# A change to a kernel

A Trainium2 kernel in raw Bass. Each change is traced through the code before it is run; then its result is given, and at the end why.

## The inputs

From the reference program:

~~~python
kernel_name = 'mk_dlrm_tower_d1_rec_r8_455df3'
~~~

The reference program's inputs, by name, type and shape:

~~~text
dense_ctx: float32 [2048, 16]
ids: int32 [2048, 27]
tbl_0: float32 [1000, 128]
tbl_1: float32 [1250, 128]
tbl_2: float32 [125000, 128]
tbl_3: float32 [1250, 128]
tbl_4: float32 [1250, 128]
tbl_5: float32 [1000, 128]
tbl_6: float32 [12500, 128]
tbl_7: float32 [12500, 128]
tbl_8: float32 [1000, 128]
tbl_9: float32 [1250, 128]
tbl_10: float32 [1250, 128]
tbl_11: float32 [12500, 128]
tbl_12: float32 [1000, 128]
tbl_13: float32 [1250, 128]
tbl_14: float32 [1000, 128]
tbl_15: float32 [1000, 128]
tbl_16: float32 [1250, 128]
tbl_17: float32 [1000, 128]
tbl_18: float32 [1250, 128]
tbl_19: float32 [12500, 128]
tbl_20: float32 [1250, 128]
tbl_21: float32 [1000, 128]
tbl_22: float32 [12500, 128]
tbl_23: float32 [12500, 128]
tbl_24: float32 [12500, 128]
tbl_25: float32 [12500, 128]
tbl_26: float32 [1250, 128]
W_top1: float32 [367, 512]
b_top1: float32 [512]
W_top2: float32 [512, 256]
b_top2: float32 [256]
W_top3: float32 [256, 1]
~~~

## The kernel

This version passes the check below. Lines that stand in the diff are not repeated here, as marked.

~~~python
import concourse.bass as bass
from concourse import mybir
from contextlib import ExitStack
# ... lines 4 to 14 stand in the diff
CR = 125
CHUNKS = [TABLE_ROWS[f] // CR for f in HOT]
FROM = [sum(CHUNKS[:h]) for h in range(NH + 1)]
NCH = FROM[NH]
CH = max(CHUNKS)
KINDS = sorted(set(CHUNKS))
CR0 = 112
NDIST = (NF - 1) // 2
JC = 9
KC = NF // JC
KP = JC * NDIST
ND = 16
D0 = P - KP
D1 = ND - D0
KROWS = [P, KP + D1 + 1, KP]
H1, H2 = 512, 256
# ... lines 31 to 52 stand in the diff
def dlrm_tower(nc, x):
    fp32, f32r, i32 = mybir.dt.float32, mybir.dt.float32r, mybir.dt.int32
    ALU = mybir.AluOpType
    ACT = mybir.ActivationFunctionType
    with ExitStack() as ctx:
        def sb(name, shape, dt=fp32):
            return ctx.enter_context(nc.sbuf_tensor(name, shape, dt))
        def ps(name, shape):
            return ctx.enter_context(nc.psum_tensor(name, shape, fp32))
        def sem(name):
            return ctx.enter_context(nc.semaphore(name))
# ... lines 64 to 76 stand in the diff
        w3 = sb("w3", [P, M2])
        b2 = sb("b2", [P, M2])
# ... lines 79 to 90 stand in the diff
        ps_h2 = ps("ps_h2", [P, 4, P])
        last_h1 = [ps_hot[0][:, 0:P], ps_hot[1][:, 0:P], ps_tr[0][:, 0, :], ps_tr[1][:, 0, :]]
        last_h2 = [ps_dot[0][:, 0:P // 32, :].rearrange("p g i -> p (g i)"), ps_h1[:, 0, :]]
        cold_ids_ready = [sem(f"cold_ids_ready{part}") for part in range(2)]
        hot_ids_ready = [sem(f"hot_ids_ready{i}") for i in range(NI)]
        raw_ready = [sem(f"raw_ready{h}") for h in range(NH)]
        w1_ready = sem("w1_ready")
        w2_ready = sem("w2_ready")
        w3_ready = sem("w3_ready")
        b2_ready = sem("b2_ready")
        dense_ready = [sem(f"dense_ready{i}") for i in range(2)]
        row_number_ready = sem("row_number_ready")
        ident_zero = sem("ident_zero")
        ident_ready = sem("ident_ready")
        cleared = sem("cleared")
        hi_ready = sem("hi_ready")
# ... lines 107 to 115 stand in the diff
        dots_stored = [sem(f"dots_stored{i}") for i in range(2)]
        z_ready = [sem(f"z_ready{i}") for i in range(2)]
        l1_done = sem("l1_done")
        h1_ready = sem("h1_ready")
        l2_done = sem("l2_done")
        h2_ready = sem("h2_ready")
        l3_done = sem("l3_done")
        l1_part_done = sem("l1_part_done")
        h1_part_ready = sem("h1_part_ready")
        l2_part_done = sem("l2_part_done")
# ... lines 126 to 182 stand in the diff
                    sp.dma_start(w1[0:k, c, :], x["w1"][at:at + k, :]).then_inc(w1_ready, 16)
# ... lines 184 to 244 stand in the diff
                      allow_small_or_imprecise_dtypes=True).then_inc(row_number_ready, 1)
            pool.iota(row_number[:, 1, :], pattern=[[1, CH]], base=0, channel_multiplier=KINDS[1],
                      allow_small_or_imprecise_dtypes=True).then_inc(row_number_ready, 1)
            pool.memset(ident[:, :], 0.0).then_inc(ident_zero, 1)
# ... lines 249 to 510 stand in the diff
    from concourse.bass_utils import run_bass_kernel_spmd
    nc = bacc.Bacc("TRN2", target_bir_lowering=False, num_devices=1)
    ids = np.ascontiguousarray(inputs["ids"])
    w1 = np.ascontiguousarray(inputs["W_top1"])
    npairs = NF * NDIST
    order = pair_rows()
# ... lines 517 to 523 stand in the diff
        "b1": np.ascontiguousarray(inputs["b_top1"]),
        "w2": np.ascontiguousarray(inputs["W_top2"]),
        "b2": np.ascontiguousarray(inputs["b_top2"]),
        "w3": np.ascontiguousarray(inputs["W_top3"]),
    }
    for f in range(NF):
        arrays[f"tbl_{f}"] = np.ascontiguousarray(inputs[f"tbl_{f}"])
    x = {name: nc.dram_tensor(f"in_{name}", a.shape, mybir.dt.from_np(a.dtype), kind="ExternalInput").ap()
         for name, a in arrays.items()}
    x["cold"] = [x[f"tbl_{f}"] for f in COLD]
    x["hot"] = [x[f"tbl_{f}"] for f in HOT]
    x["y"] = nc.dram_tensor("out_y", (BATCH, 1), mybir.dt.float32, kind="ExternalOutput").ap()
    dlrm_tower(nc, x)
    r = run_bass_kernel_spmd(nc, [{f"in_{name}": a for name, a in arrays.items()}], core_ids=[0])
    return r.results[0]["out_y"]
~~~

## The check

Each version is built for the chip and then run in the instruction-level simulator with its race detector on. The run must end, and the outputs must be finite and agree with the reference within bounds. A version can fail by a data race, a semaphore race, a deadlock, NaN or inf, wrong values, a read of memory that it has not written, or a refusal by the build. The simulator fills memory that was never written with NaN and refuses most reads of bytes that still belong to an earlier tile.

## Change 1, to the kernel above

~~~diff
--- before.py
+++ after.py
@@ -4,11 +4,11 @@
 P = 128
 BATCH = 2048
 NF = 27
-ST = 4
-NS = BATCH // (ST * P)
+NT = BATCH // P
+NU = NT // 2
 TABLE_ROWS = [1000, 1250, 125000, 1250, 1250, 1000, 12500, 12500, 1000, 1250, 1250, 12500, 1000, 1250, 1000, 1000,
               1250, 1000, 1250, 12500, 1250, 1000, 12500, 12500, 12500, 12500, 1250]
-HOT = [f for f in range(NF) if TABLE_ROWS[f] == 1000] + [26, 20]
+HOT = [f for f in range(NF) if TABLE_ROWS[f] == 1000] + [26, 20, 18]
 COLD = [f for f in range(NF) if f not in HOT]
 SLOTS = COLD + HOT
 NH, NC = len(HOT), len(COLD)
@@ -31,22 +31,31 @@
 M1, M2 = H1 // P, H2 // P
 SG = 32
 HG = SG // 2
-IW = NF + NDIST
+RP = NF - 1
+SR = NF * RP + 1 + NDIST
 TG = 4
 NG = -(-NC // TG)
-BACK = 3
-PART_ROWS = [TG * BACK, NC - TG * BACK]
-NI = 4
-NO = 4
+HALF = 2 * P
+NR = 4
+NI = 10
+NO = 8
 NB = 4
-LAG1 = 2
-LAG2 = 3
-assert ST == 4 and LAG1 < LAG2 < ST and NCH % NO == 0 and NH % 2 == 0
+SHARE = NCH // 2
+DONE = [SHARE * s // 47 for s in (6, 12, 18, 24, 28, 33, 39, 47)]
+TR, PRODUCTS, LAYER1, LAYER2, LAYER3 = 0, 4, 5, 6, 7
+LEAD = 4
+assert NCH % 2 == 0 and NG == 4 and LEAD < NO
 def pair_rows():
     rows = []
     for j in range(NF):
         for d in range(1, NDIST + 1):
-            a, b = SLOTS[j], SLOTS[(j + d) % NF]
+            if j + d < NF:
+                of = j, j + d
+            elif j < NF - 1:
+                of = j + 1, j + d - RP
+            else:
+                of = 0, NDIST + d
+            a, b = SLOTS[of[0]], SLOTS[of[1]]
             hi, lo = max(a, b), min(a, b)
             rows.append(hi * (hi - 1) // 2 + lo)
     return rows
@@ -64,13 +73,13 @@
         eT = sb("eT", [P, 2, P, NF + NH])
         table_hi = sb("table_hi", [CR, NCH, P], f32r)
         table_lo = sb("table_lo", [CR, NCH, P], f32r)
-        rows = [sb(f"rows{t}", [P, NC, P]) for t in range(ST)]
-        hot_ids = [sb(f"hot_ids{i}", [P, ST * P], i32) for i in range(NI)]
-        onehot = sb("onehot", [CR, NO, ST * P], f32r)
+        rows = [sb(f"rows{r}", [P, NC, P]) for r in range(NR)]
+        hot_ids = [sb(f"hot_ids{i}", [P, HALF], i32) for i in range(NI)]
+        onehot = sb("onehot", [CR, NO, HALF], f32r)
         row_number = sb("row_number", [P, len(KINDS), CH])
-        cold_ids = sb("cold_ids", [P, NS * ST, NC], i32)
+        cold_ids = sb("cold_ids", [P, NT, NC], i32)
         ident = sb("ident", [P, P])
-        dots = [sb(f"dots{i}", [P, IW, SG]) for i in range(2)]
+        dots = sb("dots", [P, 2, NF, SG])
         zT = [sb(f"zT{i}", [P, KC, P]) for i in range(2)]
         w1 = sb("w1", [P, KC, H1])
         w2 = sb("w2", [P, M1, H2])
@@ -79,12 +88,12 @@
         h1 = sb("h1", [P, M1, P])
         h2 = sb("h2", [P, M2, P])
         y = sb("y", [1, P])
-        raw = sb("raw", [CR, CH * P])
-        places = [dots[0][0:CR, :, :].rearrange("p i g -> p (i g)"), dots[1][0:CR, :, :].rearrange("p i g -> p (i g)"),
-                  w2[0:CR, :, :].rearrange("p c n -> p (c n)"), raw[:, :]]
+        places = [rows[NR - 1][0:CR, :, :].rearrange("p f d -> p (f d)"),
+                  dots[0:CR, :, :, :].rearrange("p i j g -> p (i j g)"),
+                  w1[0:CR, :, :].rearrange("p c n -> p (c n)"), w2[0:CR, :, :].rearrange("p c n -> p (c n)")]
         staging = [places[h % NB][:, 0:CHUNKS[h] * P].rearrange("p (c d) -> p c d", d=P) for h in range(NH)]
-        scratch = [nc.dram_tensor(f"dots_scratch{i}", (SG, IW, P), fp32, kind="Internal").ap() for i in range(2)]
-        ps_hot = [ps(f"ps_hot{i}", [P, ST * P]) for i in range(2)]
+        scratch = [nc.dram_tensor(f"dots_scratch{i}", (SR, P), fp32, kind="Internal").ap() for i in range(2)]
+        ps_hot = [ps(f"ps_hot{i}", [P, 2 * HALF]) for i in range(2)]
         ps_tr = [ps(f"ps_tr{i}", [P, TG, P]) for i in range(2)]
         ps_dot = [ps(f"ps_dot{i}", [P, HG, 32]) for i in range(2)]
         ps_h1 = ps("ps_h1", [P, M1, P])
@@ -107,9 +116,9 @@
         lo_ready = sem("lo_ready")
         onehot_ready = sem("onehot_ready")
         onehot_used = sem("onehot_used")
-        hot_read = [sem(f"hot_read{i}") for i in range(2)]
-        rows_ready = [[sem(f"rows_ready{t}_{part}") for part in range(2)] for t in range(ST)]
-        transposed = [sem(f"transposed{t}") for t in range(ST)]
+        hot_read = sem("hot_read")
+        rows_ready = [[sem(f"rows_ready{r}_{g}") for g in range(NG)] for r in range(NR)]
+        transposed = sem("transposed")
         tr_read = [sem(f"tr_read{i}") for i in range(2)]
         dot_done = [sem(f"dot_done{i}") for i in range(2)]
         dot_read = [sem(f"dot_read{i}") for i in range(2)]
@@ -126,57 +135,66 @@
         h2_part_ready = sem("h2_part_ready")
         y_ready = sem("y_ready")
         y_stored = sem("y_stored")
-        sync_waited = sem("sync_waited")
         block = ctx.enter_context(nc.Block())
-        def tile(n, t):
-            return ST * n + t
-        def uses(n, t):
-            return (ST // 2) * n + t // 2
-        def column0(t):
-            return NH * (t // 2)
-        def landed(n, part):
-            return 16 * PART_ROWS[part] * (n + 1)
-        def tr_pair(t, g):
-            return (NG * t + g) % 2
-        def bank_uses(n, t, g):
-            return (NG * ST // 2) * n + (NG * t + g) // 2
-        def banks_through(n, t, pair):
-            return (NG * ST // 2) * n + (NG * (t + 1) + 1 - pair) // 2
-        def hot_uses(n, h):
-            return (NH // 2) * n + h // 2
-        def ids_uses(n, h):
-            return len(range(h % NI, NH, NI)) * n + h // NI
+        LAST = NT - 1
+        def hot_column(u):
+            return (NH + NC) * (u % 2)
+        def column0(k):
+            return NH * (k // 2 % 2)
+        def pieces(k):
+            return [(0, NC, NH), (NC, NH, 0)] if k // 2 % 2 == 0 else [(0, NF, 0)]
         def chunks(h):
             return range(FROM[h], FROM[h + 1])
         def in_table(table, h):
             return table[:, FROM[h]:FROM[h + 1]]
-        def behind(n, t, lag):
-            return (n, t - lag) if t >= lag else (n - 1, ST + t - lag)
-        LAST = [(NS - 1, t) for t in range(ST)]
+        def table_of(c):
+            return next(h for h in range(NH) if c < FROM[h + 1])
+        def chunks_before(k, s):
+            of = NCH * (k // 2 + 1) + SHARE * (k % 2) + (DONE[s - 1] if s else 0)
+            return min(of, NCH * NU)
         def group(g):
             return range(TG * g, min(TG * g + TG, NC))
+        def chunks_through(e):
+            return NCH * (e // NH) + FROM[e % NH + 1]
+        def uses(k):
+            return k // 2
         def load_table(engine, h):
             of = x["hot"][h].rearrange("(p c) d -> p c d", p=CR)
             for at in (slice(0, CR0), slice(CR0, CR)):
                 engine.dma_start(staging[h][at], of[at]).then_inc(raw_ready[h], 16)
-        def store_dots(engine, i, groups):
+        def copy_products(copy, k, q):
+            for slot, count, row in pieces(k):
+                last = copy(dots[:, k % 2, slot:slot + count, HG * q:HG * q + HG],
+                            ps_dot[q][:, :, row:row + count].rearrange("p g i -> p i g"))
+            return last
+        def stored(k):
+            return 16 * sum(4 * len(pieces(j)) + 1 for j in range(k % 2, k, 2))
+        def store_dots(engine, k, groups):
             for s in groups:
-                engine.dma_start(scratch[i][:, :, SG * s:SG * s + SG], dots[i][SG * s:SG * s + SG, :, :])\
-                  .then_inc(dots_stored[i], 16)
+                for slot, count, row in pieces(k):
+                    to = scratch[k % 2][1 + RP * slot:1 + RP * (slot + count), SG * s:SG * s + SG]
+                    at = SG * s + row
+                    engine.dma_start(to.rearrange("(j i) g -> j i g", i=RP), dots[at:at + count, k % 2, 1:NF, :])                      .then_inc(dots_stored[k % 2], 16)
+        def store_first_slot(engine, k):
+            to = scratch[k % 2][1 + NF * RP:SR, :].rearrange("i (s g) -> s i g", g=SG)
+            at = pieces(k)[0][2]
+            engine.dma_start(to, dots[at:P:SG, k % 2, NF - NDIST:NF, :]).then_inc(dots_stored[k % 2], 16)
         @block.sync
         def _(sp):
-            def wait(signal, count):
-                sp.wait_ge(signal, count)
-                sp.sem_inc(sync_waited, 1)
-            def load_hot_ids(n, h):
-                ids = x["hot_ids"][h:h + 1, bass.ds(n * (ST * P), ST * P)].rearrange("a s -> (a s)")
-                sp.dma_start(hot_ids[h % NI][:, :], ids.partition_broadcast(P))\
-                  .then_inc(hot_ids_ready[h % NI], 16)
-            def store_y(n, t):
-                wait(y_ready, tile(n, t) + 1)
-                sp.dma_start(x["y"][bass.ds(tile(n, t) * P, P), :].rearrange("s o -> o s"), y[0:1, :])\
-                  .then_inc(y_stored, 16)
+            def load_hot_ids(e):
+                u, h = e // NH, e % NH
+                if e >= NI:
+                    sp.wait_ge(onehot_ready, chunks_through(e - NI))
+                ids = x["hot_ids"][h:h + 1, HALF * u:HALF * u + HALF].rearrange("a s -> (a s)")
+                sp.dma_start(hot_ids[e % NI][:, :], ids.partition_broadcast(P)).then_inc(hot_ids_ready[e % NI], 16)
+            def store_y(k):
+                sp.wait_ge(y_ready, k + 1)
+                sp.dma_start(x["y"][P * k:P * k + P, :].rearrange("s o -> o s"), y[0:1, :]).then_inc(y_stored, 16)
             def load_weights():
+                with nc.allow_non_contiguous_dma(reason="256 weights onto the partitions, once"):
+                    sp.dma_start(w3[:, :], x["w3"].rearrange("(m p) o -> p (m o)", p=P)).then_inc(w3_ready, 16)
+                    sp.dma_start(b2[:, :], x["b2"].rearrange("(m p) -> p m", p=P)).then_inc(b2_ready, 16)
+                sp.wait_ge(lo_ready, max(range(2, NH, NB)) + 1)
                 at = 0
                 for c in range(KC):
                     k = KROWS[c] - (c == 1)
@@ -184,61 +202,54 @@
                     at += k
                 bias_row = w1[KROWS[1] - 1:KROWS[1], 1, :]
                 sp.dma_start(bias_row, x["b1"].rearrange("(a n) -> a n", a=1)).then_inc(w1_ready, 16)
-                with nc.allow_non_contiguous_dma(reason="256 weights onto the partitions, once"):
-                    sp.dma_start(w3[:, :], x["w3"].rearrange("(m p) o -> p (m o)", p=P)).then_inc(w3_ready, 16)
-                    sp.dma_start(b2[:, :], x["b2"].rearrange("(m p) -> p m", p=P)).then_inc(b2_ready, 16)
-                sp.wait_ge(lo_ready, max(range(2, NH, NB)) + 1)
+                sp.wait_ge(lo_ready, max(range(3, NH, NB)) + 1)
                 sp.dma_start(w2[:, :, :], x["w2"].rearrange("(c p) n -> p c n", p=P)).then_inc(w2_ready, 16)
                 sp.wait_ge(cleared, 4)
-            def supertile(n, first=False, final=False):
-                for h in range(NI, NH):
-                    if first:
-                        sp.wait_ge(lo_ready, h - NB + 1)
-                        load_table(sp, h)
-                    wait(onehot_ready, NCH * n + FROM[h - NI + 1])
-                    load_hot_ids(n, h)
-                if first:
-                    load_weights()
-                if not final:
-                    wait(onehot_ready, NCH * (n + 1))
-                for t in range(ST):
-                    i = t % 2
-                    end = final and t == ST - 1
-                    samples = bass.ds(tile(n, t) * P, P)
-                    wait(z_ready[i], 16 * KC * uses(n, t))
-                    wait(dot_read[0], tile(n, t) + 1)
-                    wait(dot_read[1], tile(n, t) + 1)
-                    store_dots(sp, i, range(2) if end else range(4))
-                    if not (first and t == 0):
-                        wait(l1_done, tile(n, t) - 1)
-                    sp.dma_start(zT[i][KP:P, 0, :], x["dense"][0:D0, samples]).then_inc(dense_ready[i], 16)
-                    sp.dma_start(zT[i][KP:KP + D1, 1, :], x["dense"][D0:ND, samples]).then_inc(dense_ready[i], 16)
-                    if not (first and t < LAG2 or end):
-                        store_y(*behind(n, t, LAG2))
-                    if not final:
-                        load_hot_ids(n + 1, t)
-                    wait(dots_stored[i], 64 * (uses(n, t) + 1))
-                    for c in range(KC):
-                        pairs = bass.AP(scratch[i].tensor, (JC * c * IW + JC * c + 1) * P,
-                                        [[(IW + 1) * P, JC], [P, NDIST], [1, P]])
-                        sp.dma_start(zT[i][0:KP, c, :], pairs).then_inc(z_ready[i], 16)
-            sp.dma_start(cold_ids[:, 0:ST, :], x["cold_ids"][:, 0:ST, :]).then_inc(cold_ids_ready[0], 16)
-            load_hot_ids(0, 0)
+            sp.dma_start(cold_ids[:, 0:NR, :], x["cold_ids"][:, 0:NR, :]).then_inc(cold_ids_ready[0], 16)
+            load_hot_ids(0)
             load_table(sp, 0)
-            load_hot_ids(0, 1)
+            load_hot_ids(1)
             load_table(sp, 2)
-            load_hot_ids(0, 2)
-            load_hot_ids(0, 3)
-            sp.dma_start(cold_ids[:, ST:, :], x["cold_ids"][:, ST:, :]).then_inc(cold_ids_ready[1], 16)
-            supertile(0, first=True)
-            with sp.Fori(1, NS - 1) as n:
-                supertile(n)
-            supertile(NS - 1, final=True)
-            for n, t in LAST[ST - LAG2 - 1:]:
-                store_y(n, t)
-            sp.wait_ge(y_stored, 16 * ST * NS)
+            load_hot_ids(2)
+            load_hot_ids(3)
+            sp.dma_start(cold_ids[:, NR:, :], x["cold_ids"][:, NR:, :]).then_inc(cold_ids_ready[1], 16)
+            for h in range(NB, NH):
+                sp.wait_ge(lo_ready, h - NB + 1)
+                load_table(sp, h)
+                if h < NI:
+                    load_hot_ids(h)
+            load_weights()
+            loaded = NI
+            for k in range(NT):
+                i = k % 2
+                free = [e for e in range(loaded, NH * NU) if chunks_through(e - NI) <= chunks_before(k, PRODUCTS)]
+                for e in free[0:len(free) // 2]:
+                    load_hot_ids(e)
+                if k >= 2:
+                    sp.wait_ge(z_ready[i], 16 * KC * uses(k))
+                sp.wait_ge(dot_read[0], k + 1)
+                sp.wait_ge(dot_read[1], k + 1)
+                store_dots(sp, k, range(2) if k == LAST else range(4))
+                store_first_slot(sp, k)
+                if k >= 2:
+                    sp.wait_ge(l1_done, k - 1)
+                samples = slice(P * k, P * k + P)
+                sp.dma_start(zT[i][KP:P, 0, :], x["dense"][0:D0, samples]).then_inc(dense_ready[i], 16)
+                sp.dma_start(zT[i][KP:KP + D1, 1, :], x["dense"][D0:ND, samples]).then_inc(dense_ready[i], 16)
+                sp.wait_ge(dots_stored[i], stored(k + 2))
+                for c in range(KC):
+                    pairs = bass.AP(scratch[i].tensor, (JC * c * (RP + 1) + 1) * P,
+                                    [[(RP + 1) * P, JC], [P, NDIST], [1, P]])
+                    sp.dma_start(zT[i][0:KP, c, :], pairs).then_inc(z_ready[i], 16)
+                for e in free[len(free) // 2:]:
+                    load_hot_ids(e)
+                loaded += len(free)
+                if k:
+                    store_y(k - 1)
+            store_y(LAST)
+            sp.wait_ge(y_stored, 16 * NT)
             for i in range(2):
-                sp.wait_ge(dots_stored[i], 64 * (ST // 2) * NS)
+                sp.wait_ge(dots_stored[i], stored(NT + i))
         @block.gpsimd
         def _(pool):
             pool.iota(row_number[:, 0, :], pattern=[[1, CH]], base=0, channel_multiplier=KINDS[0],
@@ -249,262 +260,256 @@
             pool.wait_ge(ident_zero, 1)
             pool.affine_select(out=ident[:, :], in_=ident[:, :], compare_op=ALU.not_equal, fill=1.0, base=0,
                                pattern=[[-1, P]], channel_multiplier=1).then_inc(ident_ready, 1)
-            for k in range(NS * ST):
-                n, t = k // ST, k % ST
-                if k in (0, ST):
-                    pool.wait_ge(cold_ids_ready[k // ST], 16)
-                if n:
-                    pool.wait_ge(transposed[t], NG * n)
-                for f in range(NC):
-                    pool.indirect_dma_start(
-                        out=rows[t][:, f, :], out_offset=None, in_=x["cold"][f][:, :],
-                        in_offset=bass.IndirectOffsetOnAxis(ap=cold_ids[:, k, f:f + 1], axis=0),
-                    ).then_inc(rows_ready[t][f // (TG * BACK)], 16)
+            for k in range(NT):
+                if k in (0, NR):
+                    pool.wait_ge(cold_ids_ready[k // NR], 16)
+                if k == NR - 1:
+                    pool.wait_ge(lo_ready, max(range(0, NH, NB)) + 1)
+                for g in range(NG):
+                    if k >= NR:
+                        pool.wait_ge(transposed, NG * (k - NR) + g + 1)
+                    for f in group(g):
+                        pool.indirect_dma_start(
+                            out=rows[k % NR][:, f, :], out_offset=None, in_=x["cold"][f][:, :],
+                            in_offset=bass.IndirectOffsetOnAxis(ap=cold_ids[:, k, f:f + 1], axis=0),
+                        ).then_inc(rows_ready[k % NR][g], 16)
         @block.vector
         def _(dve):
             def split_low(h):
                 dve.wait_ge(hi_ready, h + 1)
                 dve.tensor_tensor(in_table(table_lo, h), staging[h], in_table(table_hi, h), ALU.subtract)\
                    .then_inc(lo_ready, 1)
-            def supertile(n, first=False):
-                for h in range(NH):
-                    if first:
-                        split_low(h)
-                    dve.wait_ge(hot_ids_ready[h % NI], 16 * (ids_uses(n, h) + 1))
-                    for c in chunks(h):
-                        if not (first and c < NO):
-                            dve.wait_ge(onehot_used, NCH * n + c - NO + 1)
-                        k = c - FROM[h]
-                        row = row_number[0:CR, KINDS.index(CHUNKS[h]), k:k + 1]
-                        dve.tensor_scalar(onehot[:, c % NO, :], hot_ids[h % NI][0:CR, :], row, None,
-                                          ALU.is_equal).then_inc(onehot_ready, 1)
-                for t in range(ST):
-                    i = t % 2
-                    for g in range(NG):
-                        if tr_pair(t, g) == 1:
-                            f = group(g)
-                            dve.wait_ge(transposed[t], NG * n + g + 1)
-                            if not (first and t == 0):
-                                dve.wait_ge(dot_done[0], tile(n, t) - 1)
-                                dve.wait_ge(dot_done[1], tile(n, t) - 1)
-                            at = column0(t) + f[0]
-                            dve.tensor_copy(eT[:, i, :, at:at + len(f)],
-                                            ps_tr[1][:, 0:len(f), :].rearrange("d f s -> d s f"))\
-                               .then_inc(tr_read[1], 1)
-                    dve.wait_ge(dot_done[0], tile(n, t) + 1)
-                    dve.wait_ge(dots_stored[i], 64 * uses(n, t))
-                    dve.tensor_copy(dots[i][:, 0:NF, 0:HG], ps_dot[0][:, :, 0:NF].rearrange("p g i -> p i g"))
-                    dve.tensor_copy(dots[i][:, NF:IW, 0:HG], ps_dot[0][:, :, 0:NDIST].rearrange("p g i -> p i g"))\
-                       .then_inc(dot_read[0], 1)
+            def onehots(start, stop):
+                for n in range(start, stop):
+                    u, c = n // NCH, n % NCH
+                    h = table_of(c)
+                    e = NH * u + h
+                    if c == FROM[h] or n == start:
+                        dve.wait_ge(hot_ids_ready[e % NI], 16 * (e // NI + 1))
+                    if n >= NO:
+                        dve.wait_ge(onehot_used, n - NO + 1)
+                    row = row_number[0:CR, KINDS.index(CHUNKS[h]), c - FROM[h]:c - FROM[h] + 1]
+                    dve.tensor_scalar(onehot[:, n % NO, :], hot_ids[e % NI][0:CR, :], row, None, ALU.is_equal)\
+                       .then_inc(onehot_ready, 1)
+            def transposed_out(k, g):
+                f = group(g)
+                dve.wait_ge(transposed, NG * k + g + 1)
+                if k >= 2:
+                    dve.wait_ge(dot_done[0], k - 1)
+                    dve.wait_ge(dot_done[1], k - 1)
+                at = NH + f[0]
+                dve.tensor_copy(eT[:, k % 2, :, at:at + len(f)],
+                                ps_tr[1][:, 0:len(f), :].rearrange("d f s -> d s f")).then_inc(tr_read[1], 1)
             for i in range(2):
                 dve.memset(zT[i][96:P, 1, :], 1.0).then_inc(cleared, 1)
             for q in range(2):
                 dve.memset(ps_dot[q][:, :, :], 0.0).then_inc(cleared, 1)
             dve.wait_ge(row_number_ready, 2)
-            supertile(0, first=True)
-            with dve.Fori(1, NS) as n:
-                supertile(n)
+            for h in range(NH):
+                split_low(h)
+                onehots(FROM[h], FROM[h + 1])
+            made = NCH
+            for k in range(NT):
+                for g in (1, 3):
+                    upto = max(made, min(chunks_before(k, TR + g) + LEAD, NCH * NU))
+                    onehots(made, upto)
+                    made = upto
+                    transposed_out(k, g)
+                upto = max(made, min(chunks_before(k, LAYER1) + LEAD, NCH * NU))
+                onehots(made, upto)
+                made = upto
+                dve.wait_ge(dot_done[0], k + 1)
+                if k >= 2:
+                    dve.wait_ge(dots_stored[k % 2], stored(k))
+                copy_products(dve.tensor_copy, k, 0).then_inc(dot_read[0], 1)
         @block.scalar
         def _(act):
             def split_high(h):
                 act.wait_ge(raw_ready[h], 32)
                 act.copy(in_table(table_hi, h), staging[h]).then_inc(hi_ready, 1)
-            def hidden1(n, t):
-                act.wait_ge(l1_done, tile(n, t) + 1)
+            def looked_up(e):
+                u, h = e // NH, e % NH
+                act.wait_ge(onehot_used, chunks_through(e))
+                if u >= 2:
+                    act.wait_ge(dot_done[0], 2 * u - 2)
+                    act.wait_ge(dot_done[1], 2 * u - 2)
+                at = hot_column(u) + h
+                act.copy(eT[:, :, :, at], ps_hot[e % 2][:, 0:HALF].rearrange("d (i s) -> d i s", i=2))\
+                   .then_inc(hot_read, 1)
+            def lookups_out(k, s):
+                for e in range(NH * (k // 2 + 1), min(NH * (k // 2 + 2), NH * NU)):
+                    if chunks_before(k, s) < chunks_through(e) <= chunks_before(k, s + 1):
+                        looked_up(e)
+            def hidden1(k):
+                act.wait_ge(l1_done, k + 1)
                 act.activation(h1[:, :, :], ps_h1[:, :, :], ACT.Relu).then_inc(h1_ready, 1)
-            def hidden2(n, t):
-                act.wait_ge(l2_done, tile(n, t) + 1)
+            def hidden2(k):
+                act.wait_ge(l2_done, k + 1)
                 for m in range(M2):
                     act.activation(h2[:, m, :], ps_h2[:, m, :], ACT.Relu, bias=b2[:, m:m + 1]).then_inc(h2_ready, 1)
-            def output(n, t):
-                act.wait_ge(l3_done, tile(n, t) + 1)
-                act.wait_ge(y_stored, 16 * tile(n, t))
+            def output(k):
+                act.wait_ge(l3_done, k + 1)
+                if k:
+                    act.wait_ge(y_stored, 16 * k)
                 act.copy(y[0:1, :], ps_h2[0:1, M2, :]).then_inc(y_ready, 1)
-            def products_out(n, t):
-                i = t % 2
-                act.wait_ge(dot_done[1], tile(n, t) + 1)
-                act.wait_ge(dots_stored[i], 64 * uses(n, t))
-                act.copy(dots[i][:, 0:NF, HG:SG], ps_dot[1][:, :, 0:NF].rearrange("p g i -> p i g"))
-                act.copy(dots[i][:, NF:IW, HG:SG], ps_dot[1][:, :, 0:NDIST].rearrange("p g i -> p i g"))\
-                   .then_inc(dot_read[1], 1)
-            def transposed_out(n, t, g, first):
+            def transposed_out(k, g):
                 f = group(g)
-                act.wait_ge(transposed[t], NG * n + g + 1)
-                if not (first and t == 0):
-                    act.wait_ge(dot_done[0], tile(n, t) - 1)
-                    act.wait_ge(dot_done[1], tile(n, t) - 1)
-                at = column0(t) + f[0]
-                act.copy(eT[:, t % 2, :, at:at + len(f)],
+                act.wait_ge(transposed, NG * k + g + 1)
+                if k >= 2:
+                    act.wait_ge(dot_done[0], k - 1)
+                    act.wait_ge(dot_done[1], k - 1)
+                at = NH + f[0]
+                act.copy(eT[:, k % 2, :, at:at + len(f)],
                          ps_tr[0][:, 0:len(f), :].rearrange("d f s -> d s f")).then_inc(tr_read[0], 1)
-            def supertile(n, first=False, final=False):
-                if not first:
-                    act.wait_ge(dot_done[0], ST * n)
-                    act.wait_ge(dot_done[1], ST * n)
-                for h in range(NH):
-                    act.wait_ge(onehot_used, NCH * n + FROM[h + 1])
-                    act.copy(eT[:, :, :, NC + h:NC + h + NH + 1:NH],
-                             ps_hot[h % 2][:, :].rearrange("d (a b s) -> d b s a", a=2, b=2))\
-                       .then_inc(hot_read[h % 2], 1)
-                    if first and h + NB < NH:
-                        split_high(h + NB)
-                for t in range(ST):
-                    end = final and t == ST - 1
-                    own = [g for g in range(NG) if tr_pair(t, g) == 0]
-                    for g in own:
-                        if not (end and g >= BACK):
-                            transposed_out(n, t, g, first)
-                    if first and t == LAG2:
-                        act.wait_ge(b2_ready, 16)
-                    if not (first and t < LAG2):
-                        hidden2(*behind(n, t, LAG2))
-                    if not (first and t < LAG1):
-                        hidden1(*behind(n, t, LAG1))
-                    for g in own:
-                        if end and g >= BACK:
-                            transposed_out(n, t, g, first)
-                    if not (first and t < LAG2):
-                        output(*behind(n, t, LAG2))
-                    products_out(n, t)
             load_table(act, 1)
             load_table(act, 3)
             for h in range(NB):
                 split_high(h)
-            supertile(0, first=True)
-            with act.Fori(1, NS - 1) as n:
-                supertile(n)
-            supertile(NS - 1, final=True)
-            act.wait_ge(dot_read[0], ST * NS)
-            act.wait_ge(dot_read[1], ST * NS)
-            act.wait_ge(z_ready[1], 16 * KC * uses(*LAST[ST - 1]))
-            store_dots(act, 1, range(2, 4))
-            hidden2(*LAST[1])
-            hidden1(*LAST[2])
-            output(*LAST[1])
-            hidden2(*LAST[2])
+            for h in range(NH):
+                looked_up(h)
+                if h + NB < NH:
+                    split_high(h + NB)
+            act.wait_ge(lo_ready, NH)
+            act.wait_ge(b2_ready, 16)
+            for k in range(NT):
+                transposed_out(k, 0)
+                lookups_out(k, 0)
+                lookups_out(k, 1)
+                transposed_out(k, 2)
+                lookups_out(k, 2)
+                lookups_out(k, 3)
+                act.wait_ge(dot_done[1], k + 1)
+                if k >= 2:
+                    act.wait_ge(dots_stored[k % 2], stored(k))
+                copy_products(act.copy, k, 1).then_inc(dot_read[1], 1)
+                if k == LAST:
+                    act.wait_ge(dot_read[0], NT)
+                    act.wait_ge(dot_read[1], NT)
+                    act.wait_ge(z_ready[k % 2], 16 * KC * uses(k))
+                    store_dots(act, k, range(2, 4))
+                lookups_out(k, PRODUCTS)
+                if k:
+                    hidden1(k - 1)
+                lookups_out(k, LAYER1)
+                if k:
+                    hidden2(k - 1)
+                lookups_out(k, LAYER2)
+                if k:
+                    output(k - 1)
+                lookups_out(k, LAYER3)
             for m in range(M1):
                 act.wait_ge(l1_part_done, m + 1)
                 act.activation(h1[:, m, :], last_h1[m], ACT.Relu).then_inc(h1_part_ready, 1)
-            output(*LAST[2])
             for m in range(M2):
                 act.wait_ge(l2_part_done, m + 1)
                 act.activation(h2[:, m, :], last_h2[m], ACT.Relu, bias=b2[:, m:m + 1]).then_inc(h2_part_ready, 1)
-            output(*LAST[3])
+            output(LAST)
         @block.tensor
         def _(pe):
-            def lookups(n, first):
-                for h in range(NH):
-                    if first:
-                        pe.wait_ge(lo_ready, h + 1)
-                    pe.wait_ge(hot_read[h % 2], hot_uses(n, h))
-                    for c in chunks(h):
-                        pe.wait_ge(onehot_ready, NCH * n + c + 1)
-                        pe.matmul(ps_hot[h % 2][:, :], table_hi[:, c, :], onehot[:, c % NO, :],
-                                  start=(c == FROM[h]), stop=False)
-                        pe.matmul(ps_hot[h % 2][:, :], table_lo[:, c, :], onehot[:, c % NO, :],
-                                  start=False, stop=(c == FROM[h + 1] - 1)).then_inc(onehot_used, 1)
-            def transposes(n, t, g):
-                if g in (0, BACK):
-                    part = g // BACK
-                    pe.wait_ge(rows_ready[t][part], landed(n, part))
-                pair = tr_pair(t, g)
-                pe.wait_ge(tr_read[pair], bank_uses(n, t, g))
+            def lookups(start, stop):
+                for n in range(start, stop):
+                    u, c = n // NCH, n % NCH
+                    h = table_of(c)
+                    e = NH * u + h
+                    if c == FROM[h]:
+                        if u == 0:
+                            pe.wait_ge(lo_ready, h + 1)
+                        if e >= 2:
+                            pe.wait_ge(hot_read, e - 1)
+                    pe.wait_ge(onehot_ready, n + 1)
+                    pe.matmul(ps_hot[e % 2][:, 0:HALF], table_hi[:, c, :], onehot[:, n % NO, :],
+                              start=(c == FROM[h]), stop=False)
+                    pe.matmul(ps_hot[e % 2][:, 0:HALF], table_lo[:, c, :], onehot[:, n % NO, :],
+                              start=False, stop=(c == FROM[h + 1] - 1)).then_inc(onehot_used, 1)
+            def lookups_between(k, s):
+                lookups(chunks_before(k, s), chunks_before(k, s + 1))
+            def transposes(k, g):
+                pe.wait_ge(rows_ready[k % NR][g], 16 * len(group(g)) * (k // NR + 1))
+                if NG * k + g >= 2:
+                    pe.wait_ge(tr_read[g % 2], (NG * k + g) // 2)
                 for f in group(g):
-                    last = pe.transpose(ps_tr[pair][:, f - TG * g, :], rows[t][:, f, :], ident[:, :])
-                last.then_inc(transposed[t], 1)
-            def products(n, t, q):
+                    last = pe.transpose(ps_tr[g % 2][:, f - TG * g, :], rows[k % NR][:, f, :], ident[:, :])
+                last.then_inc(transposed, 1)
+            def products(k, q):
                 if q == 0:
                     for pair in range(2):
-                        pe.wait_ge(tr_read[pair], banks_through(n, t, pair))
-                        pe.wait_ge(hot_read[pair], hot_uses(n + 1, pair))
-                pe.wait_ge(dot_read[q], tile(n, t))
+                        pe.wait_ge(tr_read[pair], NG // 2 * (k + 1))
+                    pe.wait_ge(hot_read, NH * (k // 2 + 1))
+                if k:
+                    pe.wait_ge(dot_read[q], k)
+                at = column0(k)
                 for g in range(HG):
                     for s in range(4):
-                        e = eT[:, t % 2, SG * s + HG * q + g, column0(t):column0(t) + NF]
+                        e = eT[:, k % 2, SG * s + HG * q + g, at:at + NF]
                         last = pe.matmul(ps_dot[q][SG * s:SG * s + NF, g, 0:NF], e, e, start=True, stop=True)
                 last.then_inc(dot_done[q], 1)
-            def layer1(n, t, m, parts=False):
-                i = t % 2
-                if m == 0:
-                    pe.wait_ge(dense_ready[i], 32 * (uses(n, t) + 1))
-                    pe.wait_ge(z_ready[i], 16 * KC * (uses(n, t) + 1))
-                    pe.wait_ge(h1_ready, tile(n, t))
-                out = last_h1[m] if parts else ps_h1[:, m, :]
-                for c in range(KC):
-                    k = KROWS[c]
-                    last = pe.matmul(out, w1[0:k, c, m * P:(m + 1) * P], zT[i][0:k, c, :],
-                                     start=(c == 0), stop=(c == KC - 1))
+            def layer1(k, parts=False):
+                i = k % 2
+                pe.wait_ge(dense_ready[i], 32 * (uses(k) + 1))
+                pe.wait_ge(z_ready[i], 16 * KC * (uses(k) + 1))
+                if k:
+                    pe.wait_ge(h1_ready, k)
+                for m in range(M1):
+                    for c in range(KC):
+                        rows_c = KROWS[c]
+                        last = pe.matmul(last_h1[m] if parts else ps_h1[:, m, :],
+                                         w1[0:rows_c, c, m * P:(m + 1) * P], zT[i][0:rows_c, c, :],
+                                         start=(c == 0), stop=(c == KC - 1))
+                    if parts:
+                        last.then_inc(l1_part_done, 1)
+                if not parts:
+                    last.then_inc(l1_done, 1)
+            def layer2(k, parts=False):
                 if parts:
-                    last.then_inc(l1_part_done, 1)
-                elif m == M1 - 1:
-                    last.then_inc(l1_done, 1)
-            def layer2(n, t, parts=False):
-                if not parts:
-                    pe.wait_ge(h1_ready, tile(n, t) + 1)
-                    pe.wait_ge(y_ready, tile(n, t))
+                    pe.wait_ge(dot_read[0], NT)
                 else:
-                    pe.wait_ge(dot_read[0], NS * ST)
+                    pe.wait_ge(h1_ready, k + 1)
+                if k:
+                    pe.wait_ge(y_ready, k)
                 for m in range(M2):
-                    out = last_h2[m] if parts else ps_h2[:, m, :]
                     for c in range(M1):
                         if parts and m == 0:
                             pe.wait_ge(h1_part_ready, c + 1)
-                        last = pe.matmul(out, w2[:, c, m * P:(m + 1) * P], h1[:, c, :],
-                                         start=(c == 0), stop=(c == M1 - 1))
+                        last = pe.matmul(last_h2[m] if parts else ps_h2[:, m, :], w2[:, c, m * P:(m + 1) * P],
+                                         h1[:, c, :], start=(c == 0), stop=(c == M1 - 1))
                     if parts:
                         last.then_inc(l2_part_done, 1)
                 if not parts:
                     last.then_inc(l2_done, 1)
-            def layer3(n, t, parts=False):
+            def layer3(k, parts=False):
                 if not parts:
-                    pe.wait_ge(h2_ready, M2 * (tile(n, t) + 1))
-                else:
-                    pe.wait_ge(y_ready, tile(n, t))
+                    pe.wait_ge(h2_ready, M2 * (k + 1))
                 for m in range(M2):
                     if parts:
                         pe.wait_ge(h2_part_ready, m + 1)
                     last = pe.matmul(ps_h2[0:1, M2, :], w3[:, m:m + 1], h2[:, m, :], start=(m == 0), stop=(m == M2 - 1))
                 last.then_inc(l3_done, 1)
-            def supertile(n, first=False, final=False):
-                lookups(n, first)
-                if first:
+            pe.wait_ge(ident_ready, 1)
+            pe.wait_ge(cleared, 4)
+            lookups(0, NCH)
+            for k in range(NT):
+                for g in range(NG):
+                    transposes(k, g)
+                    lookups_between(k, TR + g)
+                products(k, 0)
+                products(k, 1)
+                lookups_between(k, PRODUCTS)
+                if k == 1:
                     pe.wait_ge(w1_ready, 16 * (KC + 1))
                     pe.wait_ge(w2_ready, 16)
                     pe.wait_ge(w3_ready, 16)
-                for t in range(ST):
-                    end = final and t == ST - 1
-                    for g in range(NG):
-                        if end and g == BACK:
-                            for m in range(BACK - 1, M1):
-                                layer1(*behind(n, t, LAG1), m)
-                            layer2(*behind(n, t, LAG2))
-                        elif g and not (first and t <= LAG1 or end and g > BACK):
-                            layer1(*behind(n, t, LAG1), g - 1)
-                        transposes(n, t, g)
-                    if not (first and t < LAG2 or end):
-                        layer2(*behind(n, t, LAG2))
-                    products(n, t, 0)
-                    if first and t == LAG1:
-                        for m in range(M1):
-                            layer1(n, 0, m)
-                    if not (first and t < LAG2):
-                        layer3(*behind(n, t, LAG2))
-                    products(n, t, 1)
-            pe.wait_ge(ident_ready, 1)
-            pe.wait_ge(cleared, 4)
-            supertile(0, first=True)
-            with pe.Fori(1, NS - 1) as n:
-                supertile(n)
-            supertile(NS - 1, final=True)
-            layer2(*LAST[1])
-            for m in range(M1):
-                layer1(*LAST[2], m)
-            layer3(*LAST[1])
-            layer2(*LAST[2])
-            for m in range(M1):
-                layer1(*LAST[3], m, parts=True)
-            layer3(*LAST[2])
-            layer2(*LAST[3], parts=True)
-            layer3(*LAST[3], parts=True)
+                if k:
+                    layer1(k - 1)
+                lookups_between(k, LAYER1)
+                if k:
+                    layer2(k - 1)
+                lookups_between(k, LAYER2)
+                if k:
+                    layer3(k - 1)
+                lookups_between(k, LAYER3)
+            layer1(LAST, parts=True)
+            layer2(LAST, parts=True)
+            layer3(LAST, parts=True)
 def kernel(**inputs):
     import numpy as np
     import concourse.bacc as bacc
@@ -517,7 +522,7 @@
     w1_rows = (order[0:KP] + list(range(npairs, npairs + D0)) + order[KP:2 * KP]
                + list(range(npairs + D0, npairs + ND)) + order[2 * KP:])
     arrays = {
-        "cold_ids": np.ascontiguousarray(ids[:, COLD].reshape(NS * ST, P, NC).transpose(1, 0, 2)),
+        "cold_ids": np.ascontiguousarray(ids[:, COLD].reshape(NT, P, NC).transpose(1, 0, 2)),
         "hot_ids": np.ascontiguousarray(ids[:, HOT].T),
         "dense": np.ascontiguousarray(np.asarray(inputs["dense_ctx"]).T),
         "w1": np.ascontiguousarray(w1[w1_rows]),
~~~

### Trace

1. The hunks in order.
   - Constants: HOT gains table 18, so NH = 11 and NC = 16. NT = 16 and NU = 8 replace the supertiles. CHUNKS is eight 8s and three 10s, so NCH = 94, SHARE = 47 and DONE = [6,12,18,24,28,33,39,47].
   - `pair_rows` follows a new pair order.
   - Buffers: rows ×4, hot_ids ×10 of 256, onehot with 8 slots, one dots tensor, raw removed, staging aliased onto rows[3], dots, w1 and w2, scratch of (SR, P).
   - Semaphores: single hot_read and transposed; rows_ready per slot and group; sync_waited removed.
   - All five engine programs are unrolled over 16 tiles; the cold_ids array is reshaped.

2. SBUF bytes per partition: eT 38912, tables 96256, rows 32768, hot_ids 10240, onehot 8192, row_number 80, cold_ids 1024, ident 512, dots 6912, zT 3072, w1 6144, w2 4096, w3 and b2 16, h1 2048, h2 1024, y 512. The sum is 211808. The Trainium skill (SBUF) gives about 208 KiB usable, 212992. The margin is about 1,000 bytes, enough to round the three small tensors up. PSUM is 2+2+2+1+1 = 8 banks.

3. Do the staging aliases fit? Tables h=8,9,10 have 10 chunks, 1280 words, on places 0, 1 and 2 with 2048, 1728 and 1536 words. Place 3 serves h=3 and 7 with 1024 of 1024. Reuse: `sp.wait_ge(lo_ready, h - NB + 1)` precedes each reload, and split_low itself follows hi_ready, so both readers are finished.

4. When are the aliased buffers first used for real? Pool at k=3 waits lo_ready 9 and place 0 ends with h=8. w1 waits 11 after h=10; w2 waits 8 after h=7. Scalar writes dots after `act.wait_ge(lo_ready, NH)`. Vector writes dots after dot_done, whose matmuls follow PE's lo_ready 11. All closed.

5. Does the prologue hang on ids? SP loads e=0..9 only, while vector needs e=10 at h=10. SP first runs load_weights, waiting lo_ready 11. `split_low(10)` comes before onehots of h=10 and needs hi_ready 11; scalar issues split_high(10) after looked_up(6), and SP loads table 10 at lo_ready 7. So 11 arrives, weights go out, and k=0 computes free = 10..23, since chunks_through(13) = 118 equals chunks_before(0,4). The first half, 10..16, waits for at most 56 onehots. e=10 arrives.

6. Steady ids. At k=0 vector makes 104, 116, then 126 onehots before its product copy; chunk 125 belongs to e=14, already loaded. Onehot 125 needs onehot_used 118, which PE reaches in its fourth lookup slot, before products. PE's fifth slot goes to 122; the next goes to 127, so vector must enter k=1, which needs only dot_done[0] and, from k=2, stores of k-2. SP's second half 17..23 is issued before any store_y. For a middle tile, ids loaded by the end of k-1 have chunks_through(e-10) up to base-23, so they reach about base+52, while tile k demands base+32 before dot_read. At k=12 the limit is 682, covering through(77)=666, so e=87 is loaded. No cycle there.

7. Slot reuse. hot_ids waits onehot_ready through e-10. Vector writes onehot n%8 after onehot_used n-7. PE starts entry e after hot_read e-1, meaning e-2 was copied. Can e-2 finish in the slot where e starts? The largest slot has 8 chunks and e-1 takes at least 8; e-2 ends at least one chunk into the slot, so e starts beyond it. Scalar's lookups_out follows PE's slot order, including products before slot 4 and each layer before its own slot.

8. Transposes. Bank g%2 has 2k+g//2 previous uses, equal to `(NG * k + g) // 2`; scalar reads g=0,2 and vector g=1,3. Pool refills group g of slot k%4 after transposed 4(k-4)+g+1. rows_ready asks 64 per round, the total of four gathers, and another round cannot begin before those transposes.

9. eT columns: hot at 0..10 or 27..37, cold 11..26. Even units read 0..26, odd 11..37. Cold copies wait dot_done k-1, so tile k-2 is finished. Hot copies for u wait 2u-2, so both tiles of u-2 are finished. Products wait tr_read 2(k+1) and hot_read 11(k//2+1); for k=15 that is 88 of 88.

10. Do the products land in the right slots? Even units have cold at PSUM rows 11..26: pieces (0,16,11) and (16,11,0) reorder both the free index and the stored partitions. Scratch row is 26j+i for i in 1..26. The reader takes 27j+d: for j+d<27 it is (j,j+d); beyond it is (j+1,j+d-26), as pair_rows says. For j=26 it takes rows 703..715, written by store_first_slot from slots 14..26, and pair_rows says (0,13+d). SR = 716, so no row is unwritten or past the end. The source partition at 11 or 0 stepping 32 gives four groups; shapes [4,13,32] agree.

11. Store counts: 9 DMAs when pieces has two entries, 5 otherwise. stored(k+2) includes tile k; stored(16) and stored(17) give all. At tile 15 SP stores groups 0 and 1 plus the first slot, scalar stores groups 2 and 3 after both dot_reads and z_ready 336. Could mixed increments satisfy a wait early? The skill's DMA page warns about sharing, but SP waits for the full total and previous totals had already been waited. Scratch overwrites wait z_ready 48·(k//2).

12. MLP. layer1(k) waits h1_ready k; layer2(k) waits y_ready k, covering ps_h2's previous output read. zT is rewritten after l1_done k-1, the layer1 of k-2. In the tail, last_h1 uses ps_hot and ps_tr, fully read by products' waits; layer2 waits dot_read[0] 16, and h1_ready 15 frees ps_h1. Scalar part reads and PE part writes use different banks. SP waits cleared 4 before writing zT. y is rewritten after y_stored 16k.

13. Forecast: no fault remains. The space sum is tight but inside. The riskiest new access is the 27j+d scratch read running off the last slot, closed by `scratch[k % 2][1 + NF * RP:SR, :]` and the wait on stored(k + 2). A pass is expected, with residual doubt on the builder's space overhead and the long id-prefetch chain.

Verdict before the run: it passes the check (chance of passing: 84 in 100).

### Result

The version passed the check.

## Why change 1 passed

A near version failed with a data race:

~~~text
RaceCondition: Single-core race (core 0)
WRITE(eT) without proper synchronization with prior op WRITE(eT) which is DVE instruction #220, but this WRITE is only synchronized with DVE instructions through #217.
Prior Instruction I-1813 : DVE TensorCopy wait:S[dot_done1]>=1 out=[dt.float32@eT_set+15:[[9728, 128], [38, 128], [1, 4]]] in=[dt.float32@ps_tr1_set:[[512, 128], [1, 128], [128, 4]]]  update:S[tr_read1]++1
Current Instruction I-3266 : ACT TensorCopy wait:S[dot_done1]>=2 out=[dt.float32@eT_set+16:[[9728, 128], [38, 256]]] in=[dt.float32@ps_hot0_set:[[512, 128], [1, 256]]]  update:S[hot_read]++1
~~~

From that version to this one (the hunks that bear on the fault; 7 others are left out):

~~~diff
--- before.py
+++ after.py
@@ -139,6 +138,10 @@
         block = ctx.enter_context(nc.Block())
         LAST = NT - 1
-        def column0(u):
-            return NH * (u % 2)
+        def hot_column(u):
+            return (NH + NC) * (u % 2)
+        def column0(k):
+            return NH * (k // 2 % 2)
+        def pieces(k):
+            return [(0, NC, NH), (NC, NH, 0)] if k // 2 % 2 == 0 else [(0, NF, 0)]
         def chunks(h):
             return range(FROM[h], FROM[h + 1])
@@ -285,5 +298,5 @@
                     dve.wait_ge(dot_done[0], k - 1)
                     dve.wait_ge(dot_done[1], k - 1)
-                at = column0(k // 2) + f[0]
+                at = NH + f[0]
                 dve.tensor_copy(eT[:, k % 2, :, at:at + len(f)],
                                 ps_tr[1][:, 0:len(f), :].rearrange("d f s -> d s f")).then_inc(tr_read[1], 1)
@@ -322,5 +334,5 @@
                     act.wait_ge(dot_done[0], 2 * u - 2)
                     act.wait_ge(dot_done[1], 2 * u - 2)
-                at = column0(u) + NC + h
+                at = hot_column(u) + h
                 act.copy(eT[:, :, :, at], ps_hot[e % 2][:, 0:HALF].rearrange("d (i s) -> d i s", i=2))\
                    .then_inc(hot_read, 1)
@@ -347,5 +359,5 @@
                     act.wait_ge(dot_done[0], k - 1)
                     act.wait_ge(dot_done[1], k - 1)
-                at = column0(k // 2) + f[0]
+                at = NH + f[0]
                 act.copy(eT[:, k % 2, :, at:at + len(f)],
                          ps_tr[0][:, 0:len(f), :].rearrange("d f s -> d s f")).then_inc(tr_read[0], 1)
@@ -427,5 +438,5 @@
                 if k:
                     pe.wait_ge(dot_read[q], k)
-                at = column0(k // 2)
+                at = column0(k)
                 for g in range(HG):
                     for s in range(4):
~~~

The layout of `eT` is the easiest place to break, because scalar writes the hot columns of the next unit while the tiles of the present one are still live.

The near version put cold at `column0(k // 2) + f[0]` and hot at `column0(u) + NC + h`. Odd units then had cold in 11 to 26, and even units had hot in 16 to 26. Its message shows this collision. The DVE write at `eT_set+15` takes columns 15 to 18: tile 2, group 1, likely, since it waits `dot_done1` for 1. The ACT write at `eT_set+16` is unit 2, h = 0, and waits for 2. That count covers tiles 0 and 1 only, while tile 2 is still in use.

Here `at = NH + f[0]` keeps cold in 11 to 26 for every tile, and `at = hot_column(u) + h` gives hot 0 to 10 or 27 to 37. Hot and cold never overlap. Hot columns of unit u meet only those of unit u-2, whose two tiles `2 * u - 2` covers. Cold of tile k meets cold of tile k-2, which `k - 1` covers. `column0(k)` and `pieces(k)` make the products follow the new order. The rule that a write needs an order with an earlier write to the same bytes comes from the message.

The trace in hindsight. The forecast was right. Step 9 decided it: it lists the disjoint columns and matches the waits `2 * u - 2` and `k - 1` to the tiles that they free. Step 13 ranked the 27j+d scratch read as riskiest, while the near version broke in `eT`.

Step 10 is false in "no row is unwritten": the stores fill rows 1 to 715 of the 716, and row 0 is never written. It is never read either, since the first read is row 1, so the verdict stands.

The space sum of 211808 bytes recounts correctly. The result settles the doubts about builder overhead and the id-prefetch chain, for the build and the simulator only; a chip was not run.

To carry over. When writes for a later unit run ahead into a shared buffer with alternating column ranges, list every range by unit parity and check that each overlap is with a tile that the wait's count covers, including overlaps between different kinds of data.
